# A change to a kernel

A Trainium2 kernel in raw Bass. Each change is traced through the code before it is run; then its result is given, and at the end why.

## The inputs

From the reference program:

~~~python
kernel_name = 'mk_cond_seq_d2_seqx_r2_06de17'
~~~

The reference program's inputs, by name, type and shape:

~~~text
x: float32 [8, 512, 512]
cond_2048: float32 [8, 1024]
mask_BxSx1_fk1: float32 [8, 512, 1]
L0_cond_ln_w: float32 [512]
L0_cond_ln_b: float32 [512]
L0_cond_Wq: float32 [512, 512]
L0_cond_bq: float32 [512]
L0_cond_Wk: float32 [512, 512]
L0_cond_bk: float32 [512]
L0_cond_Wv: float32 [512, 512]
L0_cond_bv: float32 [512]
L0_cond_W_emb: float32 [1024, 1024]
L0_cond_b_emb: float32 [1024]
L0_cond_ln2_w: float32 [512]
L0_cond_ln2_b: float32 [512]
L0_cond_W_out: float32 [512, 512]
L0_cond_b_out: float32 [512]
L1_cond_ln_g: float32 [512]
L1_cond_ln_b: float32 [512]
L1_cond_ada_w: float32 [1536, 1024]
L1_cond_ada_b: float32 [1536]
L1_cond_in_proj_w: float32 [2048, 512]
L1_cond_conv_w: float32 [1024, 4]
L1_cond_conv_b: float32 [1024]
L1_cond_x_proj_w: float32 [96, 1024]
L1_cond_dt_proj_w: float32 [1024, 64]
L1_cond_dt_proj_b: float32 [1024]
L1_cond_A_log: float32 [1024, 16]
L1_cond_D_param: float32 [1024]
L1_cond_out_proj_w: float32 [512, 1024]
~~~

## The kernel

This version passes the check below. Parts that the changes do not touch are left out, as marked.

~~~python
from contextlib import ExitStack
import concourse.bass as bass
from concourse import mybir
F32 = mybir.dt.float32
ALU = mybir.AluOpType
ACT = mybir.ActivationFunctionType
AX = mybir.AxisListType
P = 128
EPS = 1e-5
MASK_BIAS = 1e6
def build(nc, d):
    B, T, D = d["x"].shape
    TT, DT = T // P, D // P
    H = 8
    DH = D // H
    PAIRS = H // 2
    KC = d["cond"].shape[1]
    DI = d["w_out2"].shape[0]
    CT = DI // P
    N = 16
    R = 64
    XP = R + 2 * N
    NU = 2
    UN = N // NU
    NG = 4
    GN = N // NG
    WR = 4
    UB = CT * UN
    assert (TT, DT, CT, XP) == (4, 4, 8, 96)
    col, at = {}, 0
# ... lines 31 to 33 left out
        col[name] = at
        at += n
    NCOL = at
    assert NCOL == d["cols"].shape[1]
    ctx = ExitStack()
    with ctx:
        def sb(name, n):
            return ctx.enter_context(nc.sbuf_tensor(name, [P, n], F32))
        def sem(name):
            return ctx.enter_context(nc.semaphore(name))
        cols = sb("cols", NCOL)
# ... lines 45 to 54 left out
        stats = sb("stats", TT * 6)
        mv = sb("mv", TT * 2)
# ... lines 57 to 64 left out
        mv3 = sb("mv3", TT * 2)
        rstd3 = sb("rstd3", TT)
        nmr3 = sb("nmr3", TT)
# ... lines 68 to 81 left out
        TD = TT * D
        ARENA = 37888
        arena = sb("arena", ARENA)
        def views(*sizes):
            out, o = [], 0
            for n in sizes:
                out.append(arena[:, o:o + n])
                o += n
            assert o <= ARENA, o
            return out
# ... lines 92 to 99 left out
        xn, xr, xh, ek, q_sb, v_sb, y_sb = (tiled(a, TT) for a in (a_xn, a_xr, a_xh, a_ek, a_q, a_v, a_y))
        xnT, ekT, eqT, sT, xhT = (tiled(a, DT) for a in (a_xnT, a_ekT, a_eqT, a_sT, a_xhT))
# ... lines 102 to 114 left out
        bankA = ctx.enter_context(nc.psum_tensor("bankA", [P, 4, 512], F32))
        bankB = ctx.enter_context(nc.psum_tensor("bankB", [P, 4, 512], F32))
# ... lines 117 to 119 left out
        S = {n: sem(n) for n in (
# ... lines 121 to 132 left out
        STEPS = [["D1", "Z1", "O0"], ["D2", "O1", "O2"], ["D3", "Z2", "O3", "I0"], ["D4", "I1", "I2", "Z3", "I3"],
                 ["D5", "I4", "I5", "Z4", "I6"], ["D6", "I7", "Z5"], ["D7", "Z6", "P"], ["D8", "Z7", "Z8"]]
        assert STEPS[-1][-1] == f"Z{CT}"
        PRODUCTS = {"D": 1, "Z": DT, "O": CT, "I": DT, "P": CT}
        def has(name, first, last):
            return not (first and name[0] == "O") and not (last and (name[0] in "IP" or name[1:] == str(CT)))
        def batch_jobs(first, last):
            return [n for step in STEPS for n in step if has(n, first, last)]
        def spread(c, first, last):
            seq = []
            for n in STEPS[c]:
                if has(n, first, last):
                    seq += [(n, k) for k in range(PRODUCTS[n[0]])]
            share = max(len(seq), 3 * UN // 2)
            return [[x for n, x in enumerate(seq) if n * UN // share == k] for k in range(UN)]
        def read_at(late, kinds, first, last):
            out = [[] for _ in range(UB)]
            for c in range(CT):
                for e, part in enumerate(spread(c, first, last)):
                    for name, k in part:
                        if k == PRODUCTS[name[0]] - 1 and name[0] in kinds and name != f"Z{CT}":
                            out[min(c * UN + e + late, UB - 1)].append(name)
            return out
        DVE_AHEAD, ACT_AHEAD, POOL_AHEAD = 3, 4, 3
        JOBS_A_BATCH = len(batch_jobs(False, False))
# ... lines 158 to 169 left out
        def job(copy, it, name):
            n = number[copy, name]
            k = n // 2
            return n % 2, (it * JOBS_A_BATCH + k if copy in ("odd", "even") else k)
        def job_before(copy, it):
            n = number[copy, "D1"] - 1
            k = n // 2
            return n % 2, (it * JOBS_A_BATCH + k if copy in ("odd", "even") else k)
        COPIES_LOOP = [("odd", 1), ("even", 2)]
        def l0_iterations(eng, body):
            body(0, False, True, True)
            body(1, True, True, True)
            with eng.Fori(2, B - 1) as i:
                body(i, True, True, True)
            body(B - 1, True, True, False)
            body(B, True, False, False)
        def l1_iterations(eng, body):
            body("first", 0, 0, 0, True, False)
            with eng.Fori(0, B // 2 - 1) as it:
                for copy, off in COPIES_LOOP:
                    body(copy, it, it * 2 + off, off % 2, False, False)
            body("last", 0, B - 1, (B - 1) % 2, False, True)
        def started(b):
            return not (isinstance(b, int) and b == 0)
        BY_LAST_USE = (1, 2, 3, 0)
        def second(b):
            return isinstance(b, int) and b == 1
        block = ctx.enter_context(nc.Block())
        @block.sync
        def _(sp_):
            sp_.dma_start(cols[:, :], d["cols"]).then_inc(S["cols_in"], 16)
            sp_.dma_start(xn, d["x"][0].rearrange("(t p) n -> p t n", p=P)).then_inc(S["x_in"], 16)
            for w, name, s in ((wk, "wk", "wk_in"), (wq, "wq", "wq_in"), (wv, "wv", "wv_in")):
                sp_.dma_start(w, d[name].rearrange("(k p) n -> p k n", p=P)).then_inc(S[s], 16)
# ... lines 204 to 210 left out
            def second_weights():
                sp_.wait_ge(S["gate_row"], 1)
                sp_.dma_start(d["gate_d"], gate_sb[0:B, :]).then_inc(S["gate_stored"], 16)
                sp_.dma_start(w_in, d["w_in"].rearrange("(k p) n -> p k n", p=P)).then_inc(S["w2_in"], 16)
                sp_.dma_start(w_out2, d["w_out2"].rearrange("(k p) n -> p k n", p=P)).then_inc(S["w2_in"], 16)
                sp_.dma_start(w_xp, d["w_xp"].rearrange("(k p) n -> p k n", p=P)).then_inc(S["w2_in"], 16)
                sp_.dma_start(w_dt, d["w_dt"]).then_inc(S["w2_in"], 16)
            def l0(i, prev, cur_, nxt):
                if cur_:
                    if started(i):
                        sp_.wait_ge(S["kb_done"], DT * i)
                        sp_.sem_inc(S["sync_passed"], 1)
                    sp_.dma_start(maskrow, d["mask"][bass.ds(i, 1), :].to_broadcast([P, T])).then_inc(S["mask_in"], 16)
                if prev:
                    if second(i):
                        sp_.wait_ge(S["emb_mm"], 1)
                    else:
                        sp_.wait_ge(S["x1_stored"], 16 * (i - 1))
                        sp_.sem_inc(S["sync_passed"], 1)
                        sp_.wait_ge(S["xh_done"], TT * (i - 1))
                        sp_.sem_inc(S["sync_passed"], 1)
                    sp_.dma_start(xr, d["x"][bass.ds(i - 1, 1), :, :].rearrange("a (t p) n -> p (a t) n", p=P)).then_inc(S["xr_in"], 16)
                if cur_ and not nxt:
                    sp_.wait_ge(S["v_mm"], TT * B)
                    sp_.wait_ge(S["xh_stored"], 16)
                    load_xm(0, 0)
                if nxt:
                    sp_.wait_ge(S["xnT_mm"], DT * (i + 1))
                    sp_.sem_inc(S["sync_passed"], 1)
                    sp_.dma_start(xn, d["x"][bass.ds(i + 1, 1), :, :].rearrange("a (t p) n -> p (a t) n", p=P)).then_inc(S["x_in"], 16)
                if prev:
                    sp_.wait_ge(S["x1_done"], TT * i)
                    sp_.sem_inc(S["sync_passed"], 1)
                    sp_.dma_start(d["x1"][bass.ds(i - 1, 1), :, :].rearrange("a (t p) n -> p (a t) n", p=P), xr).then_inc(S["x1_stored"], 16)
                    sp_.wait_ge(S["xhT_sb"], DT * i)
                    sp_.sem_inc(S["sync_passed"], 1)
                    sp_.dma_start(d["xh"][bass.ds(i - 1, 1), :, :].rearrange("a (m p) t -> p (a m) t", p=P), xhT).then_inc(S["xh_stored"], 16)
                if not started(i):
                    second_weights()
            def load_xm(b, par):
                sp_.dma_start(xmT[par], d["xh"][bass.ds(b, 1), :, :].rearrange("a (m p) t -> p (a m) t", p=P)).then_inc(S["xm_in"], 16)
            def load_bc(b):
                sp_.wait_ge(S["xd_done"], b + 1)
                sp_.sem_inc(S["sync_passed"], 1)
                sp_.dma_start(d["bc_d"], xd[R:XP, :]).then_inc(S["bcd_stored"], 16)
                sp_.wait_ge(S["bcd_stored"], 16 * (b + 1))
                sp_.sem_inc(S["sync_passed"], 1)
# ... lines 258 to 261 left out
                        sp_.sem_inc(S["sync_passed"], 1)
# ... lines 263 to 265 left out
                        sp_.sem_inc(S["sync_passed"], 1)
                    sp_.dma_start(a_cb[:, g * GN * T:(g + 1) * GN * T], rows[:, (N + g * GN) * T:(N + (g + 1) * GN) * T].to_broadcast([P, GN * T])).then_inc(c_in[g], 16)
            def outputs(b):
                rows = lambda name, t: d[name][bass.ds(b, 1), t * P:(t + 1) * P, :].rearrange("a p n -> p (a n)")
                if started(b):
                    sp_.wait_ge(S["o_scaled"], TT * b)
                    sp_.sem_inc(S["sync_passed"], 1)
                sp_.dma_start(gate_bc, d["gate_d"][bass.ds(b, 1), :].to_broadcast([P, D])).then_inc(S["gbc_in"], 16)
                for t in range(TT + 1):
                    if t < TT:
                        if t >= 2 or started(b):
                            sp_.wait_ge(out_stored[t % 2], 16 * (2 * b + t // 2))
                            sp_.sem_inc(S["sync_passed"], 1)
# ... lines 279 to 281 left out
                        sp_.sem_inc(S["sync_passed"], 1)
# ... lines 283 to 288 left out
            def l1(copy, it, b, par, first, last):
                if not last:
                    if not first:
                        sp_.wait_ge(S["reduced"], UB * b)
                        sp_.sem_inc(S["sync_passed"], 1)
                    load_xm(b + 1, 1 - par)
                if not first:
                    outputs(b - 1)
                if not last:
                    load_bc(b + 1)
# ... lines 299 to 303 left out
        def _(pe):
            def transposes(out, blocks):
                for k, blk in enumerate(blocks):
                    mm = pe.transpose(out[:, k * P:(k + 1) * P], blk, ident[:, :])
                return mm
            def product(out, lhs, rhs, kt):
                for k in range(kt):
                    mm = pe.matmul(out, lhs(k), rhs(k), start=(k == 0), stop=(k == kt - 1))
                return mm
            def conditions():
                pe.wait_ge(S["cond_act"], 1)
                pe.wait_ge(S["wemb_in"], 16)
                pe.wait_ge(S["xnT_sb"], DT)
                cv = cond[:, :].rearrange("p (k b) -> p k b", k=KC)
                for m in range(2 * DT):
                    mm = product(bankA[:, 1, m * B:(m + 1) * B], lambda k: w_emb[:, k, m * P:(m + 1) * P], lambda k: cv[:, k, :], KC)
                mm.then_inc(S["emb_mm"], 1)
                pe.wait_ge(S["wada_in"], 16)
                for m in range(2 * DT):
                    product(bankA[:, 2, m * B:(m + 1) * B], lambda k: w_ada[:, k, m * P:(m + 1) * P], lambda k: cv[:, k, :], KC)
                product(bankA[0:B, 3, :], lambda k: cv[:, k, :], lambda k: w_ada[:, k, 2 * D:3 * D], KC).then_inc(S["ada_mm"], 1)
            def next_norm(i):
                pe.wait_ge(S["xh_done"], TT * i)
                for m in BY_LAST_USE:
                    if m == 0 and not (isinstance(i, int) and i == B):
                        pe.wait_ge(S["att_sb"], 2 * (i + 1))
                    transposes(bankA[:, m, :], [xh[:, t, m * P:(m + 1) * P] for t in range(TT)]).then_inc(S["xhT_mm"], 1)
            def l0(i, prev, cur_, nxt):
                begun = started(i)
                if cur_:
                    pe.wait_ge(S["xn_done"], TT * (i + 1))
                    for m in range(DT):
                        if begun:
                            pe.wait_ge(S["ek_sb"], TT * i)
                            pe.wait_ge(S["att_sb"], 2 * i)
                            if not second(i):
                                pe.wait_ge(S["xhT_sb"], DT * (i - 1))
                        transposes(bankA[:, m, :], [xn[:, t, m * P:(m + 1) * P] for t in range(TT)]).then_inc(S["xnT_mm"], 1)
                    pe.wait_ge(S["xnT_sb"], DT * (i + 1))
                    if not begun:
                        pe.wait_ge(S["wk_in"], 16)
                    for m in range(DT):
                        if begun:
                            pe.wait_ge(S["y_sb"], TT * (i - 1) + m + 1)
                        product(bankB[:, m, :], lambda k: wk[:, k, m * P:(m + 1) * P], lambda k: xnT[:, k, :], DT).then_inc(S["kT_mm"], 1)
                if prev:
                    if not cur_:
                        pe.wait_ge(S["w2_in"], 64)
                        pe.wait_ge(S["y_sb"], TT * i)
                        whole("pre", 0, 0, ["I0", "I1", "I2"])
                        pe.wait_ge(S["xhT_sb"], DT * (i - 1))
                    pe.wait_ge(S["yn_done"], TT * i)
                    for m in range(DT):
                        transposes(bankA[:, m, :], [y_sb[:, t, m * P:(m + 1) * P] for t in range(TT)]).then_inc(S["yT_mm"], 1)
                    if not cur_:
                        whole("pre", 0, 0, ["I3"])
                if cur_:
                    if not begun:
                        pe.wait_ge(S["wq_in"], 16)
                    for t in range(TT):
                        pe.wait_ge(S["kb_done"], DT * i + t + 1)
                        product(bankB[:, t, :], lambda k: xnT[:, k, t * P:(t + 1) * P], lambda k: wq[:, k, :], DT).then_inc(S["q_mm"], 1)
                if prev:
                    pe.wait_ge(S["sT_done"], DT * i)
                    for t in range(TT):
                        product(bankA[:, t, :], lambda k: sT[:, k, t * P:(t + 1) * P], lambda k: wo[:, k, :], DT).then_inc(S["wo_mm"], 1)
                if not cur_:
                    whole("pre", 0, 0, ["I4", "I5", "I6", "I7"])
# ... lines 372 to 376 left out
                for t in range(TT):
                    pe.wait_ge(S["q_biased"], TT * i + t + 1)
                    product(bankB[:, t, :], lambda k: xnT[:, k, t * P:(t + 1) * P], lambda k: wv[:, k, :], DT).then_inc(S["v_mm"], 1)
                pe.wait_ge(S["k_exp"], DT * (i + 1))
                for t in range(TT):
                    if prev:
                        pe.wait_ge(S["x1_done"], TT * (i - 1) + t + 1)
                    transposes(bankA[:, t, :], [ekT[:, m, t * P:(t + 1) * P] for m in range(DT)]).then_inc(S["ekt_mm"], 1)
                pe.wait_ge(S["q_exp"], TT * (i + 1))
                for m in range(DT):
                    pe.wait_ge(S["v_done"], TT * i + m + 1)
                    transposes(bankB[:, m, :], [q_sb[:, t, m * P:(m + 1) * P] for t in range(TT)]).then_inc(S["eqT_mm"], 1)
                pe.wait_ge(S["ek_sb"], TT * (i + 1))
                for h in range(PAIRS):
                    mm = product(bankA[:, 0, h * P:(h + 1) * P], lambda t: ek[:, t, h * P:(h + 1) * P],
                                 lambda t: v_sb[:, t, h * P:(h + 1) * P], TT)
                mm.then_inc(S["att_mm"], 1)
                if prev:
                    next_norm(i)
                pe.wait_ge(S["att_sb"], 2 * (i + 1))
                pe.wait_ge(S["eqT_sb"], DT * (i + 1))
                for t in range(TT):
                    for h in range(PAIRS):
                        mm = pe.matmul(bankB[:, t, h * P:(h + 1) * P], eqT[:, h, t * P:(t + 1) * P], att[:, h, :], start=True, stop=True)
                    mm.then_inc(S["y_mm"], 1)
                if not begun:
                    conditions_after(pe)
            def conditions_after(pe):
                conditions()
                pe.wait_ge(S["emb_col"], 1)
                pe.wait_ge(S["ada_col"], 1)
                pe.wait_ge(S["gate_row"], 1)
            def run(copy, it, b, par, name, ks):
                bank, before = job(copy, it, name)
                out = gbank[bank]
                kind, j = name[0], int(name[1:] or 0)
                nb, npar = (0, 0) if copy == "pre" else (b + 1, 1 - par)
                if ks[0] == 0:
                    if number[copy, name] >= 2:
                        pe.wait_ge(freed[bank], before)
                    if kind == "I" and j == 0:
                        pe.wait_ge(S["xmT_done"], DT * (nb + 1))
                    elif kind == "P":
                        pe.wait_ge(S["u_done"], CT * (nb + 1))
                    elif kind == "D" and j in (0, CT):
                        pe.wait_ge(S["xd_done"], nb + 1)
                    elif kind == "O" and j == 0:
                        pe.wait_ge(S["y_done"], CT * (b + 1 if copy == "post" else b))
                for k in ks:
                    ends = dict(start=(k == 0), stop=(k == PRODUCTS[kind] - 1))
                    if kind == "I":
                        mm = pe.matmul(out, w_in[:, k, j * P:(j + 1) * P], xmT[npar][:, k, :], **ends)
                    elif kind == "P":
                        mm = pe.matmul(out[0:XP, :], w_xp[:, k, :], uy[npar][:, k, :], **ends)
                    elif kind == "D":
                        c = j % CT
                        mm = pe.matmul(out, w_dt[:, c * P:(c + 1) * P], xd[0:R, :], **ends)
                    elif kind == "Z":
                        c = j % CT
                        zp = npar if copy == "pre" or j == CT else par
                        mm = pe.matmul(out, w_in[:, k, DI + c * P:DI + (c + 1) * P], xmT[zp][:, k, :], **ends)
                    else:
                        opar = par if copy == "post" else 1 - par
                        mm = pe.matmul(out, uy[opar][:, k, j * P:(j + 1) * P], w_out2[:, k, :], **ends)
                if ks[-1] == PRODUCTS[kind] - 1:
                    mm.then_inc(filled[bank], 1)
            def whole(copy, b, par, names):
                for name in names:
                    run(copy, 0, b, par, name, range(PRODUCTS[name[0]]))
# ... lines 446 to 454 left out
                            mm = pe.matmul(ybank, ident[:, :], work[:, (c * UN + k) % WR, n, :],
                                           start=(k == 0 and n == 0), stop=(k == UN - 1 and n == NU - 1))
                        mm.then_inc(S["reduced"], 1)
                        for name in dict.fromkeys(n for n, _ in parts[k]):
                            run(copy, it, b, par, name, [q for n, q in parts[k] if n == name])
            pe.wait_ge(S["ident_made"], 2)
            l0_iterations(pe, l0)
            whole("pre", 0, 0, ["P", "D0", "Z0"])
            l1_iterations(pe, l1)
            whole("post", B - 1, (B - 1) % 2, [f"O{t}" for t in range(TT)])
        @block.scalar
        def _(act):
            act.wait_ge(S["cols_in"], 16)
            act.activation(neg_a[:, :], cols[:, col["a_log"]:col["a_log"] + N * CT], ACT.Exp).then_inc(S["nega"], 1)
            def normalise0(i):
                act.wait_ge(S["ln_norm"], 4 * (i + 1))
                for t in range(TT):
                    act.activation(xn[:, t, :], xn[:, t, :], ACT.Identity, scale=rstd[:, t:t + 1], bias=nmr[:, t:t + 1]).then_inc(S["xn_done"], 1)
            def xh_out(i):
                for n, m in enumerate(BY_LAST_USE):
                    act.wait_ge(S["xhT_mm"], DT * (i - 1) + n + 1)
                    if n == 0 and not second(i):
                        act.wait_ge(S["xh_stored"], 16 * (i - 1))
                    act.activation(xhT[:, m, :], bankA[:, m, :], ACT.Identity).then_inc(S["xhT_sb"], 1)
            def l0(i, prev, cur_, nxt):
                if cur_:
                    for m in range(DT):
                        if started(i) and m == 0:
                            act.wait_ge(S["v_mm"], TT * i)
                        act.wait_ge(S["xnT_mm"], DT * i + m + 1)
                        act.activation(xnT[:, m, :], bankA[:, m, :], ACT.Identity, scale=cols[:, col["ln_w"] + m:col["ln_w"] + m + 1],
                                       bias=cols[:, col["ln_b"] + m:col["ln_b"] + m + 1]).then_inc(S["xnT_sb"], 1)
                    if not started(i):
                        act.wait_ge(S["cond_in"], 16)
                        act.activation(cond[:, :], cond[:, :], ACT.Silu).then_inc(S["cond_act"], 1)
                    for m in range(DT):
                        act.wait_ge(S["kmax_done"], DT * i + m + 1)
                        act.activation(ekT[:, m, :], ekT[:, m, :], ACT.Exp, bias=nkmax[:, m:m + 1], accum_out=ksum[:, m:m + 1]).then_inc(S["k_exp"], 1)
                if prev and not cur_:
                    conv_starts(range(3))
                if prev:
                    act.wait_ge(S["cur0_set"], 2 * i)
                    for m in range(DT):
                        act.wait_ge(S["yT_mm"], DT * (i - 1) + m + 1)
                        if m == 0 and not second(i):
                            act.wait_ge(S["wo_mm"], TT * (i - 1))
                        act.activation(sT[:, m, :], bankA[:, m, :], ACT.Silu, scale=cur[:, m:m + 1], bias=cur[:, DT + m:DT + m + 1]).then_inc(S["sT_done"], 1)
                if prev and not cur_:
                    for j in range(3):
                        conv_silu(0, 0, j)
                    conv_starts(range(3, CT))
                if cur_:
                    for t in range(TT):
                        act.wait_ge(S["q_shift"], TT * i + t + 1)
                        act.activation(q_sb[:, t, :], q_sb[:, t, :], ACT.Exp).then_inc(S["q_exp"], 1)
                if prev:
                    act.wait_ge(S["ln3_norm"], 4 * i)
                    for t in range(TT):
                        if not second(i):
                            act.wait_ge(S["xhT_mm"], DT * (i - 1))
                        act.activation(xh[:, t, :], xr[:, t, :], ACT.Identity, scale=rstd3[:, t:t + 1], bias=nmr3[:, t:t + 1]).then_inc(S["xh_done"], 1)
                if cur_:
                    for m in range(DT):
                        act.wait_ge(S["eqT_mm"], DT * i + m + 1)
                        act.activation(eqT[:, m, :], bankB[:, m, :], ACT.Identity).then_inc(S["eqT_sb"], 1)
                    if prev:
                        xh_out(i)
                    if nxt:
                        normalise0(i + 1)
                    else:
                        condition(0, 0)
                    act.wait_ge(S["ln2_norm"], 4 * (i + 1))
                    for t in range(TT):
                        act.activation(y_sb[:, t, :], y_sb[:, t, :], ACT.Identity, scale=rstd2[:, t:t + 1], bias=nmr2[:, t:t + 1]).then_inc(S["yn_done"], 1)
                else:
                    xh_out(i)
            def condition(b, par):
                act.wait_ge(S["cur1_set"], 2 * (b + 1))
                act.wait_ge(S["xm_in"], 16 * (b + 1))
                for m in range(DT):
                    act.activation(xmT[par][:, m, :], xmT[par][:, m, :], ACT.Identity, scale=cur[:, 3 * DT + m:3 * DT + m + 1],
                                   bias=cur[:, 4 * DT + m:4 * DT + m + 1]).then_inc(S["xmT_done"], 1)
            def conv_start(copy, it, name, b, npar):
                j = int(name[1])
                bank, before = job(copy, it, name)
                act.wait_ge(filled[bank], before + 1)
                act.activation(uy[npar][:, j, :], gbank[bank], ACT.Identity, scale=cols[:, col["conv_w"] + 4 * j + 3:col["conv_w"] + 4 * j + 4],
                               bias=cols[:, col["conv_b"] + j:col["conv_b"] + j + 1]).then_inc(S["conv_a"], 1)
            def conv_silu(b, npar, j):
                act.wait_ge(S["conv_tap"], 3 * (CT * b + j + 1))
                act.activation(uy[npar][:, j, :], uy[npar][:, j, :], ACT.Silu).then_inc(S["u_done"], 1)
            def evacuate_P(copy, it, b):
                bank, before = job(copy, it, "P")
                act.wait_ge(filled[bank], before + 1)
                if started(b):
                    act.wait_ge(S["bcd_stored"], 16 * b)
                act.activation(xd[0:XP, :], gbank[bank][0:XP, :], ACT.Identity).then_inc(S["xd_done"], 1)
                act.wait_ge(S["xd_done"], b + 1)
                act.sem_inc(freed[bank], 1)
            def softplus(copy, it, name, tile):
# ... lines 555 to 561 left out
                act.activation(dt[:, c % 2, :], gbank[bank], ACT.Relu, bias=bias)
                act.activation(sp, gbank[bank], ACT.Abs, bias=bias).then_inc(S["sp_step"], 1)
                act.wait_ge(S["sp_step"], 3 * tile + 1)
                act.sem_inc(freed[bank], 1)
                act.activation(sp, sp, ACT.Exp, scale=-1.0).then_inc(S["sp_step"], 1)
                act.wait_ge(S["sp_step"], 3 * tile + 2)
                act.activation(sp, sp, ACT.Ln, bias=1.0).then_inc(S["sp_step"], 1)
            def silu_z(bank, before, c, tile):
                act.wait_ge(filled[bank], before + 1)
                if not (isinstance(tile, int) and tile < 2):
                    act.wait_ge(S["y_done"], tile - 1)
                act.activation(sz[:, c % 2, :], gbank[bank], ACT.Silu).then_inc(S["sz_done"], 1)
                act.wait_ge(S["sz_done"], tile + 1)
                act.sem_inc(freed[bank], 1)
            def conv_starts(tiles):
                for j in tiles:
                    conv_start("pre", 0, f"I{j}", 0, 0)
            normalise0(0)
            l0_iterations(act, l0)
            for j in range(3, CT):
                conv_silu(0, 0, j)
            evacuate_P("pre", 0, 0)
            act.wait_ge(S["dA_zeroed"], 1)
            softplus("pre", 0, "D0", 0)
            def l1(copy, it, b, par, first, last):
# ... lines 587 to 621 left out
        def _(dve):
            def column(name, j):
                return cols[:, col[name] + j:col[name] + j + 1]
            def moments(src, st, m_v, s, before):
                for t in range(TT):
                    e = dve.bn_stats(st[:, 6 * t:6 * t + 6], src[:, t, :])
                e.then_inc(s, 1)
                dve.wait_ge(s, before + 1)
                dve.memset(spare[:, :], 0.0)
                for t in range(TT):
                    e = dve.bn_aggr(m_v[:, 2 * t:2 * t + 2], st[:, 6 * t:6 * t + 6])
                e.then_inc(s, 1)
# ... lines 634 to 638 left out
            def columns():
                v = embv[:, :].rearrange("p (m b) -> p m b", m=2 * DT)
                a = adav[:, :].rearrange("p (m b) -> p m b", m=2 * DT)
                def vec(name, n=DT):
                    return cols[:, col[name]:col[name] + n].rearrange("p (m a) -> p m a", a=1).to_broadcast([P, n, B])
                dve.wait_ge(S["emb_mm"], 1)
                dve.tensor_tensor(v, bankA[:, 1, 0:2 * DT * B].rearrange("p (m b) -> p m b", b=B), vec("b_emb", 2 * DT), ALU.add).then_inc(S["emb_col"], 1)
                dve.wait_ge(S["ada_mm"], 1)
                dve.tensor_tensor(a, bankA[:, 2, 0:2 * DT * B].rearrange("p (m b) -> p m b", b=B), vec("b_ada", 2 * DT), ALU.add).then_inc(S["ada_col"], 1)
                dve.wait_ge(S["gate_b_in"], 16)
                dve.tensor_tensor(gate_sb[0:B, :], bankA[0:B, 3, :], gate_b[0:B, :], ALU.add).then_inc(S["gate_row"], 1)
                dve.wait_ge(S["emb_col"], 1)
                dve.wait_ge(S["ada_col"], 1)
                by_batch = lambda x: x[:, :].rearrange("p (b m) -> p m b", b=B)
                for n, (out_scale, out_shift, scale, shift, w, b) in enumerate((
                        (scale0, shift0, v[:, 0:DT, :], v[:, DT:, :], "ln2_w", "ln2_b"),
                        (scale1, shift1, a[:, DT:, :], a[:, 0:DT, :], "g1", "b1"))):
                    dve.tensor_scalar(scale, scale, 1.0, None, ALU.add).then_inc(S["pre_step"], 1)
                    dve.wait_ge(S["pre_step"], 4 * n + 2)
                    dve.tensor_tensor(by_batch(out_scale), scale, vec(w), ALU.mult).then_inc(S["pre_step"], 1)
                    dve.tensor_tensor(by_batch(out_shift), scale, vec(b), ALU.mult).then_inc(S["pre_step"], 1)
                    dve.wait_ge(S["pre_step"], 4 * n + 4)
                    dve.tensor_tensor(by_batch(out_shift), by_batch(out_shift), shift, ALU.add).then_inc(S["pre_step"], 1)
                dve.wait_ge(S["pre_step"], 9)
            def heads(x):
                return x.rearrange("p (h e) -> p h e", h=H)
            def spread(x, n):
                return x.rearrange("p (h a) -> p h a", a=1).to_broadcast([P, H, n])
            def l0(i, prev, cur_, nxt):
                begun = started(i)
                if prev:
                    if not second(i):
                        dve.wait_ge(S["sT_done"], DT * (i - 1))
                    dve.tensor_copy(cur[:, 0:DT], scale0[:, bass.ds((i - 1) * DT, DT)]).then_inc(S["cur0_set"], 1)
                    dve.tensor_copy(cur[:, DT:2 * DT], shift0[:, bass.ds((i - 1) * DT, DT)]).then_inc(S["cur0_set"], 1)
                if cur_:
                    if begun:
                        dve.wait_ge(S["mbv_done"], i)
                    else:
                        dve.wait_ge(S["cols_in"], 16)
                    dve.tensor_copy(cur[:, 2 * DT:3 * DT], cols[:, bass.ds(i * TT + col["mask"], TT)]).then_inc(S["curm_set"], 1)
                    dve.wait_ge(S["mask_in"], 16 * (i + 1))
                    dve.tensor_scalar(maskrow, maskrow, 1.0, MASK_BIAS, ALU.subtract, ALU.mult).then_inc(S["maskb_done"], 1)
# ... lines 682 to 693 left out
                            dve.wait_ge(S["bc_in"], 48)
                            if begun:
                                dve.wait_ge(S["eqT_mm"], DT * i)
                        dve.tensor_tensor(q_sb[:, t, :], bankB[:, t, :], bq_bc, ALU.add).then_inc(S["q_biased"], 1)
                        dve.wait_ge(S["q_biased"], TT * i + t + 1)
                        dve.tensor_reduce(nqmax[:, t, :], heads(q_sb[:, t, :]), AX.X, ALU.max, negate=True).then_inc(S["q_max"], 1)
                if prev and not cur_:
                    for j in range(CT // 2):
                        taps("pre", 0, f"I{j}", 0, 0)
                if prev:
                    dve.wait_ge(S["xr_biased"], i)
                    for t in range(TT):
                        dve.wait_ge(S["wo_mm"], TT * (i - 1) + t + 1)
                        dve.tensor_tensor(xr[:, t, :], bankA[:, t, :], xr[:, t, :], ALU.add).then_inc(S["x1_done"], 1)
                    dve.wait_ge(S["x1_done"], TT * i)
                    moments(xr, stats3, mv3, S["ln3_step"], 2 * (i - 1))
# ... lines 710 to 714 left out
                for t in range(TT):
                    dve.wait_ge(S["v_mm"], TT * i + t + 1)
                    if t == 0:
                        dve.wait_ge(S["mbv_done"], i + 1)
# ... lines 719 to 722 left out
                for t in range(TT):
                    dve.wait_ge(S["ekt_mm"], TT * i + t + 1)
                    dve.tensor_copy(ek[:, t, :], bankA[:, t, :]).then_inc(S["ek_sb"], 1)
                for t in range(TT):
                    dve.wait_ge(S["q_exp"], TT * i + t + 1)
                    dve.tensor_reduce(qsum[:, t, :], heads(q_sb[:, t, :]), AX.X, ALU.add).then_inc(S["q_sum"], 1)
                dve.wait_ge(S["q_sum"], TT * (i + 1))
                dve.reciprocal(a_sm[:, 80:112], a_sm[:, 48:80]).then_inc(S["q_rec"], 1)
                if nxt:
                    dve.wait_ge(S["x_in"], 16 * (i + 2))
                    moments(xn, stats, mv, S["ln_step"], 2 * (i + 1))
                dve.wait_ge(S["att_mm"], i + 1)
                dve.wait_ge(S["k_rec"], i + 1)
                pa = bankA[:, 0, :].rearrange("p (h e) -> p h e", h=PAIRS)
                for s in range(2):
                    rows = slice(s * DH, (s + 1) * DH)
                    rk = rksum[rows, :].rearrange("p (h a) -> p h a", a=1).to_broadcast([DH, PAIRS, DH])
                    dve.tensor_tensor(att[rows, :, s * DH:(s + 1) * DH], pa[rows, :, s * DH:(s + 1) * DH], rk, ALU.mult).then_inc(S["att_sb"], 1)
                dve.wait_ge(S["q_rec"], i + 1)
                for t in range(TT):
# ... lines 743 to 749 left out
            def condition_columns(b):
                if started(b):
                    dve.wait_ge(S["xmT_done"], DT * b)
                dve.tensor_copy(cur[:, 3 * DT:4 * DT], scale1[:, bass.ds(b * DT, DT)]).then_inc(S["cur1_set"], 1)
                dve.tensor_copy(cur[:, 4 * DT:5 * DT], shift1[:, bass.ds(b * DT, DT)]).then_inc(S["cur1_set"], 1)
            def taps(copy, it, name, b, npar):
                j = int(name[1])
                bank, before = job(copy, it, name)
                dve.wait_ge(S["conv_a"], CT * b + j + 1)
                u = uy[npar][:, j, :]
                for s in range(1, 4):
                    dve.scalar_tensor_tensor(u[:, s:T], gbank[bank][:, 0:T - s], column("conv_w", 4 * j + 3 - s), u[:, s:T],
                                             ALU.mult, ALU.add).then_inc(S["conv_tap"], 1)
                    dve.wait_ge(S["conv_tap"], 3 * (CT * b + j) + s)
                dve.sem_inc(freed[bank], 1)
            def make_dtu(b, par, c):
                tile = CT * b + c
                dve.wait_ge(S["dt_done"], tile + 1)
                if c == 0:
                    dve.wait_ge(S["u_done"], CT * (b + 1))
                if c or started(b):
                    dve.wait_ge(S["bx_done"], tile * UN)
                dve.tensor_tensor(dtu, dt[:, c % 2, :], uy[par][:, c, :], ALU.mult).then_inc(S["dtu_done"], 1)
                dve.wait_ge(S["dtu_done"], tile + 1)
            def times_b(b, c, k, started_):
                u = UB * b + c * UN + k
                if started_:
                    dve.wait_ge(S["reduced"], u - WR + 1)
                if c == 0 and k % 2 == 0:
                    dve.wait_ge(b_in[k // 2], 16 * (b + 1))
                two = dtu.rearrange("p (a t) -> p a t", a=1).to_broadcast([P, NU, T])
                dve.tensor_tensor(work[:, (c * UN + k) % WR, :, :], two, b_bc[:, NU * k:NU * (k + 1), :], ALU.mult).then_inc(S["bx_done"], 1)
            def gate_y(b, par, c):
                dve.wait_ge(S["reduced"], UB * b + (c + 1) * UN)
                dve.scalar_tensor_tensor(uy[par][:, c, :], uy[par][:, c, :], column("d_par", c), ybank, ALU.mult, ALU.add).then_inc(S["y_raw"], 1)
            def output(copy, it, name, b):
                t = int(name[1])
                bank, before = job(copy, it, name)
                dve.wait_ge(filled[bank], before + 1)
                if t == 0:
                    dve.wait_ge(S["gbc_in"], 16 * (b + 1))
                n = TT * b + t
                if t or started(b):
                    dve.wait_ge(S["res_added"], n)
                dve.tensor_tensor(o_tmp, gbank[bank], gate_bc, ALU.mult).then_inc(S["o_scaled"], 1)
                dve.wait_ge(S["o_scaled"], n + 1)
                dve.sem_inc(freed[bank], 1)
# ... lines 797 to 835 left out
        def _(pool):
# ... lines 837 to 843 left out
            pool.wait_ge(S["half_made"], 3)
            def norm_factors(m_v, rs, nm, made, s, n):
                pairs = m_v[:, :].rearrange("p (t two) -> p t two", two=2)
                pool.wait_ge(made, 2 * (n + 1))
                pool.tensor_tensor(var_eps[:, :], pairs[:, :, 1], eps_col[:, :], ALU.add).then_inc(s, 1)
                pool.wait_ge(s, 4 * n + 1)
                pool.tensor_tensor(rs[:, :], var_eps[:, :], minus_half[:, :], ALU.pow).then_inc(s, 1)
                pool.wait_ge(s, 4 * n + 2)
                pool.tensor_tensor(nm[:, :], pairs[:, :, 0], rs[:, :], ALU.mult).then_inc(s, 1)
                pool.wait_ge(s, 4 * n + 3)
                pool.tensor_tensor(nm[:, :], zero_col[:, :], nm[:, :], ALU.subtract).then_inc(s, 1)
            norm_factors(mv, rstd, nmr, S["ln_step"], S["ln_norm"], 0)
            pool.wait_ge(S["bc_in"], 48)
            def l0(i, prev, cur_, nxt):
                if cur_:
                    pool.wait_ge(S["curm_set"], i + 1)
                    if started(i):
                        pool.wait_ge(S["att_mm"], i)
                    for t in range(TT):
                        e = pool.tensor_tensor(v_sb[:, t, :], bv_bc, cur[:, 2 * DT + t:2 * DT + t + 1].to_broadcast([P, D]), ALU.mult)
                    e.then_inc(S["mbv_done"], 1)
                if prev:
                    pool.wait_ge(S["xr_in"], 16 * i)
                    pool.tensor_tensor(xr, xr, bo_bc.rearrange("p (a n) -> p a n", a=1).to_broadcast([P, TT, D]), ALU.add).then_inc(S["xr_biased"], 1)
                if cur_:
                    for t in range(TT):
                        pool.wait_ge(S["q_max"], TT * i + t + 1)
                        q = q_sb[:, t, :].rearrange("p (h e) -> p h e", h=H)
                        m = nqmax[:, t, :].rearrange("p (h a) -> p h a", a=1).to_broadcast([P, H, DH])
                        pool.tensor_tensor(q, q, m, ALU.add).then_inc(S["q_shift"], 1)
                if prev:
                    norm_factors(mv3, rstd3, nmr3, S["ln3_step"], S["ln3_norm"], i - 1)
                if nxt:
                    norm_factors(mv, rstd, nmr, S["ln_step"], S["ln_norm"], i + 1)
                if cur_:
                    norm_factors(mv2, rstd2, nmr2, S["ln2_step"], S["ln2_norm"], i)
            l0_iterations(pool, l0)
            def add_dt(tile, c):
                pool.wait_ge(S["sp_step"], 3 * (tile + 1))
                pool.tensor_tensor(dt[:, c % 2, :], dt[:, c % 2, :], sp, ALU.add).then_inc(S["dt_done"], 1)
            def gate(b, par, c):
                tile = CT * b + c
                pool.wait_ge(S["y_raw"], tile + 1)
                pool.wait_ge(S["sz_done"], tile + 1)
                pool.tensor_tensor(uy[par][:, c, :], uy[par][:, c, :], sz[:, c % 2, :], ALU.mult).then_inc(S["y_done"], 1)
            def residual(b, t):
                pool.wait_ge(S["o_scaled"], TT * b + t + 1)
                pool.wait_ge(res_in[t % 2], 16 * (2 * b + t // 2 + 1))
                pool.tensor_tensor(res[:, t % 2, :], res[:, t % 2, :], o_tmp, ALU.add).then_inc(S["res_added"], 1)
# ... lines 893 to 917 left out
IN = ("x", "mask", "cond", "cols", "wk", "wq", "wv", "wo", "bq", "bv", "b_out", "w_emb", "w_ada", "gate_b",
      "w_in", "w_out2", "w_xp", "w_dt")
def kernel(**inputs):
# ... lines 921 to 924 left out
    L0, L1 = "L0_cond_", "L1_cond_"
    def col(v):
        return v.reshape(-1, 128).T
    def col2(w):
        return w.reshape(-1, 128, w.shape[1]).transpose(1, 0, 2).reshape(128, -1)
    B, T, D = a["x"].shape
    cols = np.concatenate([
        col(a[L0 + "ln_w"]), col(a[L0 + "ln_b"]), col(a[L0 + "bk"]), col(a[L0 + "b_emb"]), col(a[L0 + "ln2_w"]),
        col(a[L0 + "ln2_b"]), col(a[L1 + "ln_g"]), col(a[L1 + "ln_b"]), col(a[L1 + "ada_b"]), col2(a[L1 + "conv_w"]),
        col(a[L1 + "conv_b"]), col(a[L1 + "dt_proj_b"]), col2(a[L1 + "A_log"]), col(a[L1 + "D_param"]),
        col(a["mask_BxSx1_fk1"].reshape(-1))], axis=1)
# ... lines 936 to 945 left out
    for name in IN:
        arrays[name] = np.ascontiguousarray(arrays[name])
        d[name] = nc.dram_tensor("in_" + name, arrays[name].shape, F32, kind="ExternalInput").ap()
    d["out"] = nc.dram_tensor("out", (B, T, D), F32, kind="ExternalOutput").ap()
    d["x1"] = nc.dram_tensor("x1_d", (B, T, D), F32, kind="Internal").ap()
    d["xh"] = nc.dram_tensor("xh_d", (B, D, T), F32, kind="Internal").ap()
    d["bc_d"] = nc.dram_tensor("bc_d", (32, T), F32, kind="Internal").ap()
    d["gate_d"] = nc.dram_tensor("gate_d", (B, D), F32, kind="Internal").ap()
# ... lines 954 to 957 left out
~~~

## The check

Each version is built for the chip and then run in the instruction-level simulator with its race detector on. The run must end, and the outputs must be finite and agree with the reference within bounds. A version can fail by a data race, a semaphore race, a deadlock, NaN or inf, wrong values, a read of memory that it has not written, or a refusal by the build. The simulator fills memory that was never written with NaN and refuses most reads of bytes that still belong to an earlier tile.

## Change 1, to the kernel above

~~~diff
--- before.py
+++ after.py
@@ -216,6 +216,10 @@
                 sp_.dma_start(w_xp, d["w_xp"].rearrange("(k p) n -> p k n", p=P)).then_inc(S["w2_in"], 16)
                 sp_.dma_start(w_dt, d["w_dt"]).then_inc(S["w2_in"], 16)
             def l0(i, prev, cur_, nxt):
+                if nxt:
+                    sp_.wait_ge(S["xnT_mm"], DT * (i + 1))
+                    sp_.sem_inc(S["sync_passed"], 1)
+                    sp_.dma_start(xn, d["x"][bass.ds(i + 1, 1), :, :].rearrange("a (t p) n -> p (a t) n", p=P)).then_inc(S["x_in"], 16)
                 if cur_:
                     if started(i):
                         sp_.wait_ge(S["kb_done"], DT * i)
@@ -234,10 +238,6 @@
                     sp_.wait_ge(S["v_mm"], TT * B)
                     sp_.wait_ge(S["xh_stored"], 16)
                     load_xm(0, 0)
-                if nxt:
-                    sp_.wait_ge(S["xnT_mm"], DT * (i + 1))
-                    sp_.sem_inc(S["sync_passed"], 1)
-                    sp_.dma_start(xn, d["x"][bass.ds(i + 1, 1), :, :].rearrange("a (t p) n -> p (a t) n", p=P)).then_inc(S["x_in"], 16)
                 if prev:
                     sp_.wait_ge(S["x1_done"], TT * i)
                     sp_.sem_inc(S["sync_passed"], 1)
@@ -313,7 +313,7 @@
             def conditions():
                 pe.wait_ge(S["cond_act"], 1)
                 pe.wait_ge(S["wemb_in"], 16)
-                pe.wait_ge(S["xnT_sb"], DT)
+                pe.wait_ge(S["xnT_sb"], 2 * DT)
                 cv = cond[:, :].rearrange("p (k b) -> p k b", k=KC)
                 for m in range(2 * DT):
                     mm = product(bankA[:, 1, m * B:(m + 1) * B], lambda k: w_emb[:, k, m * P:(m + 1) * P], lambda k: cv[:, k, :], KC)
@@ -328,17 +328,14 @@
                     if m == 0 and not (isinstance(i, int) and i == B):
                         pe.wait_ge(S["att_sb"], 2 * (i + 1))
                     transposes(bankA[:, m, :], [xh[:, t, m * P:(m + 1) * P] for t in range(TT)]).then_inc(S["xhT_mm"], 1)
+            def transpose_x(i, n):
+                m = BY_LAST_USE[n]
+                if n == 0:
+                    pe.wait_ge(S["xn_done"], TT * (i + 1))
+                transposes(bankA[:, m, :], [xn[:, t, m * P:(m + 1) * P] for t in range(TT)]).then_inc(S["xnT_mm"], 1)
             def l0(i, prev, cur_, nxt):
                 begun = started(i)
                 if cur_:
-                    pe.wait_ge(S["xn_done"], TT * (i + 1))
-                    for m in range(DT):
-                        if begun:
-                            pe.wait_ge(S["ek_sb"], TT * i)
-                            pe.wait_ge(S["att_sb"], 2 * i)
-                            if not second(i):
-                                pe.wait_ge(S["xhT_sb"], DT * (i - 1))
-                        transposes(bankA[:, m, :], [xn[:, t, m * P:(m + 1) * P] for t in range(TT)]).then_inc(S["xnT_mm"], 1)
                     pe.wait_ge(S["xnT_sb"], DT * (i + 1))
                     if not begun:
                         pe.wait_ge(S["wk_in"], 16)
@@ -399,6 +396,10 @@
                     for h in range(PAIRS):
                         mm = pe.matmul(bankB[:, t, h * P:(h + 1) * P], eqT[:, h, t * P:(t + 1) * P], att[:, h, :], start=True, stop=True)
                     mm.then_inc(S["y_mm"], 1)
+                    if nxt:
+                        if prev:
+                            pe.wait_ge(S["xhT_sb"], DT * (i - 1) + t + 1)
+                        transpose_x(i + 1, t)
                 if not begun:
                     conditions_after(pe)
             def conditions_after(pe):
@@ -458,6 +459,8 @@
                         for name in dict.fromkeys(n for n, _ in parts[k]):
                             run(copy, it, b, par, name, [q for n, q in parts[k] if n == name])
             pe.wait_ge(S["ident_made"], 2)
+            for n in range(DT):
+                transpose_x(0, n)
             l0_iterations(pe, l0)
             whole("pre", 0, 0, ["P", "D0", "Z0"])
             l1_iterations(pe, l1)
@@ -470,6 +473,13 @@
                 act.wait_ge(S["ln_norm"], 4 * (i + 1))
                 for t in range(TT):
                     act.activation(xn[:, t, :], xn[:, t, :], ACT.Identity, scale=rstd[:, t:t + 1], bias=nmr[:, t:t + 1]).then_inc(S["xn_done"], 1)
+            def x_out(i):
+                if started(i):
+                    act.wait_ge(S["v_mm"], TT * i)
+                for n, m in enumerate(BY_LAST_USE):
+                    act.wait_ge(S["xnT_mm"], DT * i + n + 1)
+                    act.activation(xnT[:, m, :], bankA[:, m, :], ACT.Identity, scale=cols[:, col["ln_w"] + m:col["ln_w"] + m + 1],
+                                   bias=cols[:, col["ln_b"] + m:col["ln_b"] + m + 1]).then_inc(S["xnT_sb"], 1)
             def xh_out(i):
                 for n, m in enumerate(BY_LAST_USE):
                     act.wait_ge(S["xhT_mm"], DT * (i - 1) + n + 1)
@@ -478,12 +488,6 @@
                     act.activation(xhT[:, m, :], bankA[:, m, :], ACT.Identity).then_inc(S["xhT_sb"], 1)
             def l0(i, prev, cur_, nxt):
                 if cur_:
-                    for m in range(DT):
-                        if started(i) and m == 0:
-                            act.wait_ge(S["v_mm"], TT * i)
-                        act.wait_ge(S["xnT_mm"], DT * i + m + 1)
-                        act.activation(xnT[:, m, :], bankA[:, m, :], ACT.Identity, scale=cols[:, col["ln_w"] + m:col["ln_w"] + m + 1],
-                                       bias=cols[:, col["ln_b"] + m:col["ln_b"] + m + 1]).then_inc(S["xnT_sb"], 1)
                     if not started(i):
                         act.wait_ge(S["cond_in"], 16)
                         act.activation(cond[:, :], cond[:, :], ACT.Silu).then_inc(S["cond_act"], 1)
@@ -507,6 +511,8 @@
                     for t in range(TT):
                         act.wait_ge(S["q_shift"], TT * i + t + 1)
                         act.activation(q_sb[:, t, :], q_sb[:, t, :], ACT.Exp).then_inc(S["q_exp"], 1)
+                if nxt:
+                    normalise0(i + 1)
                 if prev:
                     act.wait_ge(S["ln3_norm"], 4 * i)
                     for t in range(TT):
@@ -520,7 +526,7 @@
                     if prev:
                         xh_out(i)
                     if nxt:
-                        normalise0(i + 1)
+                        x_out(i + 1)
                     else:
                         condition(0, 0)
                     act.wait_ge(S["ln2_norm"], 4 * (i + 1))
@@ -577,6 +583,7 @@
                 for j in tiles:
                     conv_start("pre", 0, f"I{j}", 0, 0)
             normalise0(0)
+            x_out(0)
             l0_iterations(act, l0)
             for j in range(3, CT):
                 conv_silu(0, 0, j)
@@ -697,6 +704,9 @@
                         dve.tensor_tensor(q_sb[:, t, :], bankB[:, t, :], bq_bc, ALU.add).then_inc(S["q_biased"], 1)
                         dve.wait_ge(S["q_biased"], TT * i + t + 1)
                         dve.tensor_reduce(nqmax[:, t, :], heads(q_sb[:, t, :]), AX.X, ALU.max, negate=True).then_inc(S["q_max"], 1)
+                if nxt:
+                    dve.wait_ge(S["x_in"], 16 * (i + 2))
+                    moments(xn, stats, mv, S["ln_step"], 2 * (i + 1))
                 if prev and not cur_:
                     for j in range(CT // 2):
                         taps("pre", 0, f"I{j}", 0, 0)
@@ -728,9 +738,6 @@
                     dve.tensor_reduce(qsum[:, t, :], heads(q_sb[:, t, :]), AX.X, ALU.add).then_inc(S["q_sum"], 1)
                 dve.wait_ge(S["q_sum"], TT * (i + 1))
                 dve.reciprocal(a_sm[:, 80:112], a_sm[:, 48:80]).then_inc(S["q_rec"], 1)
-                if nxt:
-                    dve.wait_ge(S["x_in"], 16 * (i + 2))
-                    moments(xn, stats, mv, S["ln_step"], 2 * (i + 1))
                 dve.wait_ge(S["att_mm"], i + 1)
                 dve.wait_ge(S["k_rec"], i + 1)
                 pa = bankA[:, 0, :].rearrange("p (h e) -> p h e", h=PAIRS)
@@ -871,10 +878,10 @@
                         q = q_sb[:, t, :].rearrange("p (h e) -> p h e", h=H)
                         m = nqmax[:, t, :].rearrange("p (h a) -> p h a", a=1).to_broadcast([P, H, DH])
                         pool.tensor_tensor(q, q, m, ALU.add).then_inc(S["q_shift"], 1)
-                if prev:
-                    norm_factors(mv3, rstd3, nmr3, S["ln3_step"], S["ln3_norm"], i - 1)
                 if nxt:
                     norm_factors(mv, rstd, nmr, S["ln_step"], S["ln_norm"], i + 1)
+                if prev:
+                    norm_factors(mv3, rstd3, nmr3, S["ln3_step"], S["ln3_norm"], i - 1)
                 if cur_:
                     norm_factors(mv2, rstd2, nmr2, S["ln2_step"], S["ln2_norm"], i)
             l0_iterations(pool, l0)
~~~

### Trace

1. The hunks in order:
 - SP `l0`: the `nxt` load of `xn` (wait `xnT_mm`, inc `x_in`) moves from after `load_xm` to the top.
 - PE `conditions`: the `xnT_sb` wait goes from `DT` to `2 * DT`.
 - PE: new `transpose_x(i, n)` (`xn` into `bankA[:, m]`, inc `xnT_mm`). The transposes at the head of `l0` go, with their waits on `xn_done`, `ek_sb`, `att_sb`, `xhT_sb`.
 - PE: `transpose_x(i + 1, t)` enters the y loop. Four transposes of batch 0 run before the loop.
 - ACT: `x_out(i)` (`bankA` to `xnT`) replaces the block at the head of `l0`. `normalise0(i + 1)` moves before the xh normalisation, `x_out(i + 1)` takes its old place, and `x_out(0)` runs before the loop.
 - DVE: `moments(xn, ...)` moves to after the `q_max` loop.
 - Pool: `norm_factors(mv...)` goes before `norm_factors(mv3...)`.

2. SP load, first trip. At i=0 SP waits `xnT_mm >= 4`, then loads x[1], then the mask row. Could this wait need the mask? `xnT_mm` 1 to 4 come from PE before `l0_iterations`. They need `ident_made` and `xn_done >= 4`, from `normalise0(0)`, which needs `ln_norm >= 4` from Pool's call before its loop. DVE's moments for batch 0 are in lines left out, but Pool needs them before its `l0`, which supplies `mbv_done` and `q_shift`. The printed chain asks for nothing from the mask.
 Lifetime: all transposes of `xn` batch 0 are done when `xnT_mm` is 4, so the overwrite follows its readers. Middle trip i=2: wait 12; values 9 to 12 come from `transpose_x(2, 0..3)` at the end of PE trip 1. Last load, i=B-2: wait `4(B-1)`, met at the end of trip B-3. At B-1 `nxt` is false.

3. DVE moments. At i=0 DVE waits `x_in >= 32`, which x[0] and x[1] make. Its earlier `mask_in >= 16` comes from SP after that load is issued, so no cycle forms. For i=2, `x_in >= 64` is the fourth load, issued at the start of SP trip 2. To get there SP must finish trip 1, whose last wait is `xhT_sb >= 4`, supplied by ACT in trip 1.
 Is `mv` overwritten while Pool still reads it for the previous batch? Pool's last reader leads to `ln_norm`, which leads through ACT `xn_done`, PE `xnT_mm`, SP `x_in` to DVE. That chain closes it, and equally protects `rstd` and `nmr`, read by ACT before `xn_done` completes.

4. Pool order. For trip i, `norm_factors(mv...)` waits `ln_step >= 2(i+2)`. DVE now produces this directly after `q_max`, before the wo residual, so Pool is not held by `ln3_step`. `var_eps` is shared: the first call waits `s >= 4n+2`, so its pow has read `var_eps` before the next call writes it. The unawaited subtract touches only `nm` and `zero_col`.

5. ACT order. In trip i: ekT Exp, sT, q Exp, `normalise0(i+1)`, xh, eqT, `xh_out`, `x_out(i+1)`, y norm. Does `normalise0(i+1)` block something Pool or DVE needs before `ln_norm`? The needed `q_max` and `q_shift` precede it, and `x_in` is independent of this ACT trip. ACT writes `xn` in place after `ln_norm`, hence after DVE's bn_stats read it; the transposes of batch i finished before the load. Both hazards are ordered.

6. PE head of trip. `wait_ge(S["xnT_sb"], DT * (i + 1))` needs 4 at i=0. ACT's `x_out(0)` precedes its `l0`, with `started(0)` false, and `cols_in` was waited at the top of ACT's stream. The value reaches 4.

7. `bankA` after the removed waits, i=0. Batch 1 transposes go to banks 1, 2, 3, 0. Banks 1 to 3 last held ekt transposes read by DVE; `ek_sb >= 4` stands before the att product. Bank 0 last held att, read by DVE; `att_sb >= 2` stands before the y loop. Since `prev` is false, no xh result is there. Covered without the removed lines.

8. `bankA`, i=1 and middle. `next_norm(i)` fills banks 1, 2, 3, 0 with xh transposes. Before transpose t PE waits `xhT_sb >= 4(i-1)+t+1`; at i=1 these are 1, 2, 3, 4. `xh_out` evacuates with the same `BY_LAST_USE`, so count t+1 means bank m has been read. ACT may read the next bank while PE writes this one; the Trainium skill's PSUM page puts collisions at bank × quadrant, and these are different banks.

9. Does the interleave deadlock? PE's transpose t=0 waits `xn_done >= 4(i+2)`, made by ACT before its eqT evacuation, which PE has already waited on. `xh_out` needs only `xhT_mm`, given before the y loop. `x_out(i+1)` waits `v_mm >= 4(i+1)` and `xnT_mm >= 4(i+1)+n+1`; n=0..3 follow y matmuls 0..3. Those y matmuls need `eqT_sb` and `att_sb`, both before `x_out` or on DVE. No circular edge.

10. `xnT` overwrite. Readers in trip i are the kT, q and v products. The v product is last on PE, and the tensor-engine page of the Trainium skill says matmuls complete in program order, so `v_mm >= 4(i+1)` covers all three. `x_out(1)` waits `v_mm >= 4`, since `started(1)` is true. For a loop register, `isinstance` is false and the wait is kept.

11. `conditions` at i=0. It writes banks 1, 2, 3 after `transpose_x(1, ·)` filled them. `xnT_sb >= 8` means `x_out(1)` has read all four. Can 8 arrive? ACT's `x_out(1)` needs only `xnT_mm` 5 to 8, already issued. Its `cond_act` is issued earlier in ACT's `l0(0)`. SP's `second_weights` then waits `gate_row`, after x[1] has been loaded, so the chain ends.

12. The next writer of `bankA` in trip 1 is the yT transposes. The columns readers are closed by `emb_col`, `ada_col`, `gate_row` in `conditions_after`. In trip i≥2 the banks hold x transposes, read when `xnT_sb >= 4(i+1)` at the head. In trip 0 the ekt transposes follow `xnT_sb >= 4`.

13. Last trips. At i=B-1 no transpose follows; xh stays in `bankA`, and trip B keeps `wait_ge(S["xhT_sb"], DT * (i - 1))` before yT. ACT runs `condition(0, 0)` instead of `x_out`. Total `xnT_mm` is 4B: 4 before the loop, and 4 from each of trips 0 to B-2.

14. Arena overlap: the layout is left out. `xn` and `xnT` are already live from trip 0 in both versions; `load_xm(0, 0)` still waits `v_mm >= 4B`, after the last use of either.

15. Forecast: no open hazard remains. The riskiest new access is `transpose_x(i + 1, t)` into a bank just holding xh, closed by `pe.wait_ge(S["xhT_sb"], DT * (i - 1) + t + 1)`; next is `conditions`, closed by `2 * DT`. The version is expected to pass.

Verdict before the run: it passes the check (chance of passing: 92 in 100).

### Result

The version passed the check.

## Why change 1 passed

A near version failed with a data race:

~~~text
PsumBankConflict: PSUM bank conflict (core 0): PE WRITE(bankA) and the earlier Activation READ(bankA) both use PSUM bank 1, partitions 0-31, and nothing orders them: the earlier instruction is Activation instruction #27 and engine PE is only synchronized with Activation instructions through #26.
Prior Instruction I-3331 : ACT Activation wait:S[xnT_mm]>=5 out=[dt.float32@arena_set+18944:[[37888, 128], [1, 512]]] in=[dt.float32@bankA_set+512:[[2048, 128], [1, 512]], dt.float32@cols_set+5:[[264, 128], [1, 1]], dt.float32@cols_set+1:[[264, 128], [1, 1]], 0] func=ActivationFunctionType.Identity  update:S[xnT_sb]++1
[cut]
~~~

From that version to this one:

~~~diff
--- before.py
+++ after.py
@@ -314,5 +314,5 @@
                 pe.wait_ge(S["cond_act"], 1)
                 pe.wait_ge(S["wemb_in"], 16)
-                pe.wait_ge(S["xnT_sb"], DT)
+                pe.wait_ge(S["xnT_sb"], 2 * DT)
                 cv = cond[:, :].rearrange("p (k b) -> p k b", k=KC)
                 for m in range(2 * DT):
~~~

The riskiest place is where PE's `conditions()` writes `bankA[:, 1, ...]`, `bankA[:, 2, ...]` and `bankA[0:B, 3, :]`. In the old order the only x transposes before it were batch 0's, and `xnT_sb >= 4` meant ACT had read them. Now the y loop of trip 0 calls `transpose_x(1, t)` just before `conditions_after(pe)`, so banks 1, 2, 3, 0 hold batch 1, which `x_out(1)` must still read. `pe.wait_ge(S["xnT_sb"], 2 * DT)` asks for 8: four from `x_out(0)` and four from `x_out(1)`.

The near version waited for 4, already met at the head of trip 0. Its message names an ACT read of bank 1 that waits `xnT_mm>=5`, which is `x_out(1)` with m = 1. The PE write is likely the first `w_emb` product; the message's PE entry is cut. The ids fit: one `nega`, four normalise, four `x_out(0)`, one Silu, four k Exp, four q Exp, four normalise and four eqT make 26, which PE reached through `eqT_sb`; #27 is the first `x_out(1)`.

The rule that the two accesses must be ordered comes from the message; the PSUM page agrees, per bank and quadrant. In later trips the `xhT_sb` wait at t + 1 guards each bank.

The trace in hindsight. The forecast was right. Steps 8 and 11 decided it; step 11 names the very wait that the near version lacked. Two steps are false in the word "only", without harm to the verdict. In step 9 `xh_out` also waits `xh_stored >= 16 * (i - 1)` in trips after trip 1, from the store that SP issues at the end of trip i-1. In step 11 `x_out(1)` also waits `v_mm >= 4`, as step 10 says, and the v products that supply it come before the y loop on PE. Neither wait closes a cycle. Step 14 rests on the arena layout, which is left out, and step 2 on the left-out DVE code that makes the batch 0 moments. The pass settles both for the simulator: no overlap race and no startup cycle was reported. Chip behaviour is not run.

To carry over. When a software-pipelined step moves the next batch's PSUM writes ahead of a one-off user of the same banks, recount that user's wait so that it covers the new batch's readers, not only the old batch's.
